# Group-norm centring moved from the attention output into the value weights, with the turned output taken from PSUM by the Scalar engine

A Trainium2 kernel in raw Bass, reviewed for correctness before it was run.

## The reference

~~~python
import numpy as np
import jax
import jax.numpy as jnp
def _softmax(x, axis=-1):
    return jax.nn.softmax(x, axis=axis)
def _gelu(x):
    return jax.nn.gelu(x, approximate=True)
def _silu(x):
    return jax.nn.silu(x)
def _sigmoid(x):
    return jax.nn.sigmoid(x)
def _layernorm(x, axis=-1, eps=1e-05):
    m = jnp.mean(x, axis=axis, keepdims=True)
    v = jnp.var(x, axis=axis, keepdims=True)
    return (x - m) / jnp.sqrt(v + eps)
def _scatter_add(tgt, idx, src, axis=0):
    return tgt.at[idx].add(src)
def _segment_sum(src, seg, n):
    return jax.ops.segment_sum(src, seg, n)
kernel_name = 'mk_macaron_d1_jaxref_r8_2306fb'
def setup_inputs(seed: int=0):
    np.random.seed(seed)
    _w = jnp.asarray
    def _L0_attn_setup():
        import jax, jax.numpy as jnp
        import numpy as np
        NHEADS = 16
        SCALE_BASE = 512.0
        EPS = 1e-05
        def _rotate_every_two(x):
            x1 = x[..., ::2]
            x2 = x[..., 1::2]
            return jnp.stack([-x2, x1], axis=-1).reshape(x.shape)
        def _xpos(x, offset=0):
            B, T, C = x.shape
            dim_scale = (jnp.arange(0, C, 2, dtype=jnp.float32) + 0.4 * C) / (1.4 * C)
            pos = jnp.arange(offset, offset + T, dtype=jnp.float32)
            scale = dim_scale[None, :] ** (pos[:, None] / SCALE_BASE)
            inv_freq = 1.0 / 10000.0 ** (jnp.arange(0, C, 2, dtype=jnp.float32) / C)
            sinusoid = pos[:, None] * inv_freq[None, :]
            sin = jnp.repeat(jnp.sin(sinusoid) * scale, 2, axis=-1)
            cos = jnp.repeat(jnp.cos(sinusoid) * scale, 2, axis=-1)
            return x * cos[None] + _rotate_every_two(x) * sin[None]
        def _decay_mask(H, T, dtype):
            gamma = 1.0 - 2.0 ** (-5.0 - jnp.arange(H, dtype=jnp.float32))
            idx = jnp.arange(T)
            diff = idx[:, None] - idx[None, :]
            exp = jnp.where(diff >= 0, diff, 0).astype(jnp.float32)
            mask = jnp.where(diff[None] >= 0, gamma[:, None, None] ** exp[None], 0.0)
            return (mask.astype(dtype), gamma)
        key = jax.random.key(seed)
        ks = jax.random.split(key, 4)
        B, T, C = (4, 128, 256)
        s = 0.02
        return {'x': jax.random.normal(ks[0], (B, T, C), dtype=jnp.float32), 'w_qkv': jax.random.normal(ks[1], (C, 3 * C), dtype=jnp.float32) * s, 'w_g': jax.random.normal(ks[2], (C, C), dtype=jnp.float32) * s, 'w_proj': jax.random.normal(ks[3], (C, C), dtype=jnp.float32) * s, 'gn_weight': jnp.ones((C,), dtype=jnp.float32), 'gn_bias': jnp.zeros((C,), dtype=jnp.float32)}
    _L0_attn_in = _L0_attn_setup()
    def _L0_ffn_setup():
        import jax, jax.numpy as jnp
        import numpy as np
        B, S, H, I = (1, 64, 256, 768)
        def _quantized_matmul(x, w, scale):
            wq = w.astype(jnp.float8_e4m3fn).astype(x.dtype)
            y = jnp.einsum('bsi,io->bso', x, wq)
            return y * scale
        key = jax.random.key(seed)
        ks = jax.random.split(key, 7)
        return {'x': jax.random.normal(ks[0], (B, S, H), dtype=jnp.float32), 'gate_w': jax.random.normal(ks[1], (H, I), dtype=jnp.float32) * 0.02, 'up_w': jax.random.normal(ks[2], (H, I), dtype=jnp.float32) * 0.02, 'down_w': jax.random.normal(ks[3], (I, H), dtype=jnp.float32) * 0.02, 'gate_scale': jax.random.uniform(ks[4], (I,), dtype=jnp.float32, minval=0.5, maxval=1.5), 'up_scale': jax.random.uniform(ks[5], (I,), dtype=jnp.float32, minval=0.5, maxval=1.5), 'down_scale': jax.random.uniform(ks[6], (H,), dtype=jnp.float32, minval=0.5, maxval=1.5)}
    _L0_ffn_in = _L0_ffn_setup()
    _d = {'L0_attn_x': _L0_attn_in['x'], 'L0_attn_w_qkv': _L0_attn_in['w_qkv'], 'L0_attn_w_g': _L0_attn_in['w_g'], 'L0_attn_w_proj': _L0_attn_in['w_proj'], 'L0_attn_gn_weight': _L0_attn_in['gn_weight'], 'L0_attn_gn_bias': _L0_attn_in['gn_bias'], 'L0_ffn_gate_w': _L0_ffn_in['gate_w'], 'L0_ffn_up_w': _L0_ffn_in['up_w'], 'L0_ffn_down_w': _L0_ffn_in['down_w'], 'L0_ffn_gate_scale': _L0_ffn_in['gate_scale'], 'L0_ffn_up_scale': _L0_ffn_in['up_scale'], 'L0_ffn_down_scale': _L0_ffn_in['down_scale']}
    _x0 = _d['L0_attn_x']
    _d['L0_attn_x'] = jax.random.normal(jax.random.fold_in(jax.random.key(seed), 1), (1, 1024, 256), dtype=_x0.dtype)
    del _x0
    return _d
def reference(L0_attn_x, L0_attn_w_qkv, L0_attn_w_g, L0_attn_w_proj, L0_attn_gn_weight, L0_attn_gn_bias, L0_ffn_gate_w, L0_ffn_up_w, L0_ffn_down_w, L0_ffn_gate_scale, L0_ffn_up_scale, L0_ffn_down_scale):
    def _L0_attn_ref(x, w_qkv, w_g, w_proj, gn_weight, gn_bias):
        import jax, jax.numpy as jnp
        import numpy as np
        NHEADS = 16
        SCALE_BASE = 512.0
        EPS = 1e-05
        def _rotate_every_two(x):
            x1 = x[..., ::2]
            x2 = x[..., 1::2]
            return jnp.stack([-x2, x1], axis=-1).reshape(x.shape)
        def _xpos(x, offset=0):
            B, T, C = x.shape
            dim_scale = (jnp.arange(0, C, 2, dtype=jnp.float32) + 0.4 * C) / (1.4 * C)
            pos = jnp.arange(offset, offset + T, dtype=jnp.float32)
            scale = dim_scale[None, :] ** (pos[:, None] / SCALE_BASE)
            inv_freq = 1.0 / 10000.0 ** (jnp.arange(0, C, 2, dtype=jnp.float32) / C)
            sinusoid = pos[:, None] * inv_freq[None, :]
            sin = jnp.repeat(jnp.sin(sinusoid) * scale, 2, axis=-1)
            cos = jnp.repeat(jnp.cos(sinusoid) * scale, 2, axis=-1)
            return x * cos[None] + _rotate_every_two(x) * sin[None]
        def _decay_mask(H, T, dtype):
            gamma = 1.0 - 2.0 ** (-5.0 - jnp.arange(H, dtype=jnp.float32))
            idx = jnp.arange(T)
            diff = idx[:, None] - idx[None, :]
            exp = jnp.where(diff >= 0, diff, 0).astype(jnp.float32)
            mask = jnp.where(diff[None] >= 0, gamma[:, None, None] ** exp[None], 0.0)
            return (mask.astype(dtype), gamma)
        B, T, C = x.shape
        H = NHEADS
        D = C // H
        qkv = x @ w_qkv
        q, k, v = jnp.split(qkv, 3, axis=-1)
        q = _xpos(q, offset=0)
        k = _xpos(k, offset=0)
        q = q.reshape(B, T, H, D).transpose(0, 2, 1, 3)
        k = k.reshape(B, T, H, D).transpose(0, 2, 1, 3)
        v = v.reshape(B, T, H, D).transpose(0, 2, 1, 3)
        mask, _ = _decay_mask(H, T, x.dtype)
        scores = jnp.einsum('bhtd,bhsd->bhts', q, k) * D ** (-0.5)
        scores = scores * mask[None]
        y = jnp.einsum('bhts,bhsd->bhtd', scores, v)
        yg = y.transpose(0, 2, 1, 3).reshape(B * T, H, D)
        mu = jnp.mean(yg, axis=-1, keepdims=True)
        var = jnp.var(yg, axis=-1, keepdims=True)
        yn = (yg - mu) / jnp.sqrt(var + EPS)
        yn = yn.reshape(B * T, C) * gn_weight[None] + gn_bias[None]
        yn = yn.reshape(B, T, C)
        out = jax.nn.silu(x @ w_g) * yn
        return out @ w_proj
    def _L0_ffn_ref(x, gate_w, up_w, down_w, gate_scale, up_scale, down_scale):
        import jax, jax.numpy as jnp
        import numpy as np
        B, S, H, I = (1, 64, 256, 768)
        def _quantized_matmul(x, w, scale):
            wq = w.astype(jnp.float8_e4m3fn).astype(x.dtype)
            y = jnp.einsum('bsi,io->bso', x, wq)
            return y * scale
        gate = jax.nn.silu(_quantized_matmul(x, gate_w, gate_scale))
        up = _quantized_matmul(x, up_w, up_scale)
        fuse = gate * up
        return _quantized_matmul(fuse, down_w, down_scale)
    x = L0_attn_x
    x = x + 0.5 * _L0_ffn_ref(_layernorm(x, axis=-1), L0_ffn_gate_w, L0_ffn_up_w, L0_ffn_down_w, L0_ffn_gate_scale, L0_ffn_up_scale, L0_ffn_down_scale)
    x = x + _L0_attn_ref(_layernorm(x, axis=-1), L0_attn_w_qkv, L0_attn_w_g, L0_attn_w_proj, L0_attn_gn_weight, L0_attn_gn_bias)
    x = x + 0.5 * _L0_ffn_ref(_layernorm(x, axis=-1), L0_ffn_gate_w, L0_ffn_up_w, L0_ffn_down_w, L0_ffn_gate_scale, L0_ffn_up_scale, L0_ffn_down_scale)
    return x
_drawn_inputs = setup_inputs
def setup_inputs(seed=0):
    import zlib
    import numpy as np
    out = dict(_drawn_inputs(seed))
    spreads = {'L0_attn_gn_weight': (1.0, 0.6), 'L0_attn_gn_bias': (0.0, 0.8)}
    factors = {'L0_ffn_gate_scale': 5.296, 'L0_ffn_up_scale': 6.146, 'L0_ffn_down_scale': 5.964}
    for name, (base, spread) in spreads.items():
        noise = np.random.default_rng([zlib.crc32(name.encode()), seed]).standard_normal(out[name].shape)
        drawn = base * np.exp(spread * noise) if base else spread * noise
        out[name] = jnp.asarray(drawn.astype(out[name].dtype))
    for name, factor in factors.items():
        out[name] = (out[name] * factor).astype(out[name].dtype)
    return out
~~~

## The kernel before

This version passed the check below.

Parts that the change does not touch are left out, as marked.

~~~python
from contextlib import ExitStack
import numpy as np
import concourse.bass as bass
from concourse import mybir
F32, F32R, F16, U32 = mybir.dt.float32, mybir.dt.float32r, mybir.dt.float16, mybir.dt.uint32
ALU = mybir.AluOpType
ACT = mybir.ActivationFunctionType
AX = mybir.AxisListType
P = 128
T, C, I = 1024, 256, 768
H, D = 16, 16
NT = T // P
KC = C // P
NI = I // P
TH = 4
GT = TH * P
NG = NT // TH
HG = 4
EPS = 1e-5
EXP_BITS, HALF_BIT = 0x7F800000, 0x00400000
LIFT = 2.0 ** 20
GRID_MIN = 1.5 * 2.0 ** -6
W_SCALE = 1.125 * 2.0 ** 119
H_SCALE = 2.0 ** -90
F_SCALE = 2.0 ** -60
GRID_SLOTS = 3
X_ROOTS = 3
NORM_ON_ACT = [0, 1, 2, 3, 4, 5, 6, 7]
CUTS = [0, 128, 384, 768]
PIECES = [(m, a, b) for a, b in zip(CUTS, CUTS[1:]) for m in ("gate", "up")] + [("down", 0, 3), ("down", 3, 6)]
SUB_ON_POOL = [0, 1, 2, 4, 5, 6, 7]
# ... lines 32 to 34 left out
PRODUCTS = ([(g, i) for g in range(NG) for i in range(3)] + [(g, i) for g in range(NG) for i in range(3, NI)]
            + [(g, i) for g in range(NG, 2 * NG) for i in range(NI)])
PIECES_NEEDED = [2, 4, 4, 6, 6, 6]
REST_ON_POOL = [3, 4, 9, 10]
FUSE_SLOTS = 4
SG_SLOTS = 4
WARM_UP = 3
# ... lines 42 to 69 left out
def macaron(nc, x, w_qkv, w_g, w_proj, gn_w, gn_b, gate_w, up_w, down_w, gate_s, up_s, down_s,
            rotation_t, mask_t, out):
    with ExitStack() as ctx:
        def sb(name, shape, dt=F32):
            return ctx.enter_context(nc.sbuf_tensor(name, shape, dt))
        def sem(name):
            return ctx.enter_context(nc.semaphore(name))
# ... lines 77 to 81 left out
        wr = {m: sb(f"{m}_r", [P, KC * I], F32R) for m in ("gate", "up", "down")}
        wqkv = sb("wqkv", [P, KC, 3 * C])
        wg = sb("wg", [P, KC, C])
        wp = sb("wp", [P, KC, C])
# ... lines 86 to 95 left out
        h = sb("h", [P, TH, C])
        hh = sb("hh", [P, 2, KC, NG, GT], F32R)
        minus = sb("minus", [P, P], F32R)
        gact = sb("gact", [P, 2, GT])
        fuse = sb("fuse", [P, FUSE_SLOTS, GT])
        fhi = sb("fhi", [P, NG, NI, GT], F32R)
        flo = sb("flo", [P, NG, NI, GT], F32R)
        yd = sb("yd", [P, 2, C])
        h2 = sb("h2", [P, 2, KC, P])
        rc = sb("rc", [P, 2 * C])
        rs = sb("rs", [P, 2 * C])
        rot = sb("rot", [P, 2, 2 * C])
        qT = sb("qT", [P, 2, KC, P])
        qM = sb("qM", [P, KC, 2, P])
        kT = sb("kT", [P, KC, P])
        v2 = sb("v2", [P, 2, H, 2 * D])
        sc = sb("sc", [P, HG, KC, 2, P])
        kvm = sb("kvm", [P, KC, P])
        state = sb("state", [P, 2, KC, P])
        yT = sb("yT", [P, 2, KC, P])
        gsum = sb("gsum", [P, H])
        gd = sb("gd", [P, 2, C])
        gsq = sb("gsq", [P, C])
        gvar = sb("gvar", [P, H])
        gve = sb("gve", [P, H])
        grstd = sb("grstd", [P, 2, H])
        gn = sb("gn", [P, C])
        sg = sb("sg", [P, SG_SLOTS, KC, P])
        ga = sb("ga", [P, KC, P])
        go = sb("go", [P, KC, P])
        hhi, hlo = hh[:, 0], hh[:, 1]
        raws = {m: raw[:, i * KC * I:(i + 1) * KC * I] for i, m in enumerate(("gate", "up", "down"))}
        rotation = raw[:, 0:NT * 2 * C].rearrange("p (t c) -> p t c", t=NT)
        early = 2 * KC * I // (2 * C)
        ident, causal, own = msk[:, 0:P], msk[:, P:2 * P], msk[:, 2 * P:3 * P]
        gate_col, up_col = vec[:, 0:NI], vec[:, NI:2 * NI]
        gnw_col, gnb_col = vec[:, 2 * NI:2 * NI + KC], vec[:, 2 * NI + KC:2 * NI + 2 * KC]
        v_own = [v2[:, b].rearrange("p (a e) w -> p a (e w)", e=2).rearrange("p a (u w) -> p a u w", w=D)[:, :, 0::3]
                 for b in range(2)]
        def piece(base, q):
            m, a, b = PIECES[q]
# ... lines 137 to 143 left out
        bank = [ctx.enter_context(nc.psum_tensor(f"bank{i}", [P, 512], F32)) for i in range(8)]
# ... lines 145 to 149 left out
        b_qkT, b_turn = b_sc[0], b_sc[1]
        b_turned_y = [bank[7]] * (NT - 1) + [bank[5]]
        b_gn = [bank[7]] * (NT - 2) + [bank[6], bank[0]]
        x_in = [sem(f"x_in{n}") for n in range(3)]
        ident_in, mask_in, rows_in, ds_in = sem("ident_in"), sem("mask_in"), sem("rows_in"), sem("ds_in")
        raw_in = [sem(f"raw_in{q}") for q in range(len(PIECES))]
        wqkv_in, wg_in, wp_in, early_in, late_in, stored = (
            sem(n) for n in ("wqkv_in", "wg_in", "wp_in", "early_in", "late_in", "stored"))
        exp_done, clip_done, added, sub_dve, sub_pool, w_ready = (
            sem(n) for n in ("exp_done", "clip_done", "added", "sub_dve", "sub_pool", "w_ready"))
        shift_done, h_act, minus_done, high_taken = (sem(n) for n in ("shift_done", "h_act", "minus_done", "high_taken"))
        vec_turned, vec_done, ds_done, const_done, v_zero = (
            sem(n) for n in ("vec_turned", "vec_done", "ds_done", "const_done", "v_zero"))
        stats_done, aggr_done, ve_done, rstd_done, h_done, turned = (
            sem(n) for n in ("stats_done", "aggr_done", "ve_done", "rstd_done", "h_done", "turned"))
        hhi_done, hlo_done, gate_done, up_done, silu_done, fuse_done, fhi_done, flo_dve = (
            sem(n) for n in ("hhi_done", "hlo_done", "gate_done", "up_done", "silu_done", "fuse_done",
                             "fhi_done", "flo_dve"))
        flo_pool = sem("flo_pool")
        down_done, yd_done, x1_done, out_done = (sem(n) for n in ("down_done", "yd_done", "x1_done", "out_done"))
        h2_done, qk_done, rc_done, rs_done, rot_done, vg_done, v_done, sg_done = (
            sem(n) for n in ("h2_done", "qk_done", "rc_done", "rs_done", "rot_done", "vg_done", "v_done", "sg_done"))
        qk_turned, qk_copied, qT_copied = (sem(n) for n in ("qk_turned", "qk_copied", "qT_copied"))
        sc_done, sc_masked, y_done, kv_done, kvm_done, state_done = (
            sem(n) for n in ("sc_done", "sc_masked", "y_done", "kv_done", "kvm_done", "state_done"))
        yT_done, y_turned, gsum_done, gd_done, gsq_done, gvar_done, gve_done, grstd_done, gn_done = (
            sem(n) for n in ("yT_done", "y_turned", "gsum_done", "gd_done", "gsq_done", "gvar_done", "gve_done",
                             "grstd_done", "gn_done"))
        gn_turned, ga_done, go_done, proj_done, x2_done = (
            sem(n) for n in ("gn_turned", "ga_done", "go_done", "proj_done", "x2_done"))
        root_groups = ([(0, 2), (2, TH), (TH, NT)] + [(n, n + 1) for n in range(NT, 2 * NT)]
                       + [(2 * NT, 2 * NT + TH - 1), (2 * NT + TH - 1, 2 * NT + TH), (2 * NT + TH, 3 * NT - 2),
                          (3 * NT - 2, 3 * NT)])
        def roots_until(n):
            return next(i for i, (a, b) in enumerate(root_groups) if a <= n < b) + 1
        block = ctx.enter_context(nc.Block())
        @block.sync
        def _(sp):
            x_dram = x.rearrange("b (g t p) c -> (b g) p t c", g=NG, p=P)
            out_dram = out.rearrange("b (t p) c -> (b t) p c", p=P)
            w_dram = {"gate": gate_w.rearrange("(k p) n -> p k n", p=P), "up": up_w.rearrange("(k p) n -> p k n", p=P),
                      "down": down_w.rearrange("(k p) n -> p k n", p=P)}
            def load_piece(q):
                m, a, b = PIECES[q]
                src = w_dram[m][:, a:b, :] if m == "down" else w_dram[m][:, :, a:b]
                sp.dma_start(piece(raws[m], q), src).then_inc(raw_in[q], 16)
            sp.dma_start(xt[:, 0:2, :], x_dram[0][:, 0:2, :]).then_inc(x_in[0], 16)
# ... lines 197 to 205 left out
            sp.dma_start(ds[:, :], down_s.partition_broadcast(P)).then_inc(ds_in, 16)
            sp.dma_start(wqkv[:, :, :], w_qkv.rearrange("(k p) n -> p k n", p=P)).then_inc(wqkv_in, 16)
            sp.dma_start(wg[:, :, :], w_g.rearrange("(k p) n -> p k n", p=P)).then_inc(wg_in, 16)
            sp.dma_start(wp[:, :, :], w_proj.rearrange("(k p) n -> p k n", p=P)).then_inc(wp_in, 16)
# ... lines 210 to 221 left out
        def _(pool):
# ... lines 223 to 226 left out
            def roots(i):
                a, b = root_groups[i]
                pool.wait_ge(aggr_done, b)
                pool.tensor_scalar(ve[:, a:b], mv[:, a:b, 1], EPS, None, ALU.add).then_inc(ve_done, 1)
                pool.wait_ge(ve_done, i + 1)
                pool.tensor_tensor(rstd[:, a:b], ve[:, a:b], neg_half[:, 0:b - a], ALU.pow).then_inc(rstd_done, 1)
# ... lines 233 to 237 left out
            def add_down(t):
                pool.wait_ge(yd_done, t + 1)
                pool.tensor_tensor(x1[:, t, :], yd[:, t % 2, :], xt[:, t, :], ALU.add).then_inc(x1_done, 1)
            def group_roots(c):
                pool.wait_ge(gvar_done, c + 1)
                if c >= 1:
                    pool.wait_ge(grstd_done, c)
                pool.tensor_scalar(gve[:, :], gvar[:, :], 1.0 / D, EPS, ALU.mult, ALU.add).then_inc(gve_done, 1)
                pool.wait_ge(gve_done, c + 1)
                if c >= 2:
                    pool.wait_ge(gn_done, c - 1)
                pool.tensor_tensor(grstd[:, c % 2], gve[:, :], neg_half[:, :], ALU.pow).then_inc(grstd_done, 1)
            def add_state(c):
                pool.wait_ge(kvm_done, c + 1)
                if c >= 2:
                    pool.wait_ge(state_done, c - 1)
                    pool.wait_ge(gn_done, c - 1)
                pool.wait_ge(y_done, c)
                pool.tensor_tensor(state[:, (c + 1) % 2], state[:, c % 2], kvm[:, :, :], ALU.add).then_inc(state_done, 1)
            pool.memset(neg_half[:, :], -0.5).then_inc(const_done, 1)
            pool.memset(v2[:, :, :, :], 0.0).then_inc(v_zero, 1)
# ... lines 259 to 303 left out
        def _(act):
            def to_weights(q):
                if q in SUB_ON_POOL:
                    act.wait_ge(sub_pool, subs(q + 1)[1])
                else:
                    act.wait_ge(sub_dve, subs(q + 1)[0])
                nc.scalar.activation(piece(wr[PIECES[q][0]][:, :], q), packed(grid, q), ACT.Copy,
                                     scale=W_SCALE).then_inc(w_ready, 1)
            def norm_act(n):
# ... lines 313 to 317 left out
            def negative_ident():
                act.wait_ge(ident_in, 16)
                nc.scalar.activation(minus[:, :], ident, ACT.Copy, scale=-1.0 / H_SCALE).then_inc(minus_done, 1)
            def low_h(g, k):
                act.wait_ge(high_taken, KC * (g // NG) + k + 1)
                if g >= NG:
                    act.wait_ge(up_done, NG * NI)
                nc.scalar.activation(hlo[:, k, g % NG, :], turn[g][k][:, :], ACT.Copy, scale=H_SCALE).then_inc(hlo_done, 1)
            def turned_vectors():
                act.wait_ge(vec_turned, 1)
                nc.scalar.activation(vec[:, 0:NI], bank[7][:, 0:NI], ACT.Copy, scale=1.0 / (W_SCALE * H_SCALE))
                nc.scalar.activation(vec[:, NI:2 * NI], bank[7][:, NI:2 * NI], ACT.Copy,
                                     scale=F_SCALE / (W_SCALE * H_SCALE))
                nc.scalar.activation(vec[:, 2 * NI:], bank[7][:, 2 * NI:2 * NI + 2 * KC], ACT.Copy).then_inc(vec_done, 1)
            def half_scale():
                act.wait_ge(ds_in, 16)
                nc.scalar.activation(ds[:, :], ds[:, :], ACT.Copy, scale=0.5 / (W_SCALE * F_SCALE)).then_inc(ds_done, 1)
            def split_h(g, k):
                act.wait_ge(turned, (g if g < NG else g + NG) * TH + TH)
                if g >= NG:
                    act.wait_ge(up_done, NG * NI)
                nc.scalar.activation(hhi[:, k, g % NG, :], turn[g][k][:, :], ACT.Copy, scale=H_SCALE).then_inc(hhi_done, 1)
            def silu(j):
                if j == 0:
# ... lines 342 to 348 left out
            def split_f(j):
# ... lines 350 to 352 left out
                g, i = PRODUCTS[j]
                nc.scalar.activation(fhi[:, g % NG, i, :], fuse[:, j % FUSE_SLOTS, :], ACT.Copy).then_inc(fhi_done, 1)
            def copy_h2(c):
                act.wait_ge(turned, NT + c + 1)
# ... lines 357 to 359 left out
                nc.scalar.activation(h2[:, c % 2, :, :], b_turn[:, 0:C].rearrange("p (k t) -> p k t", k=KC),
                                     ACT.Copy).then_inc(h2_done, 1)
            def copy_v(c):
                act.wait_ge(vg_done, c + 1)
# ... lines 364 to 368 left out
                nc.scalar.activation(v_own[c % 2], b_vg[:, 0:C].rearrange("p (a e w) -> p a e w", e=2, w=D),
                                     ACT.Copy).then_inc(v_done, 1)
                if c >= SG_SLOTS:
                    act.wait_ge(go_done, c - SG_SLOTS + 1)
                nc.scalar.activation(sg[:, c % SG_SLOTS, :, :], b_vg[:, C:2 * C].rearrange("p (k t) -> p k t", k=KC),
                                     ACT.Silu).then_inc(sg_done, 1)
            def copy_qk(c):
                act.wait_ge(qk_turned, c + 1)
                if c == 0:
                    act.wait_ge(mask_in, 16)
                if c >= 1:
                    act.wait_ge(sc_done, c)
                q_src, k_src = (b_qkT[:, a:a + C].rearrange("p (k t) -> p k t", k=KC) for a in (0, C))
                nc.scalar.activation(kT[:, :, :], k_src, ACT.Copy)
                for m in range(2):
                    last = nc.scalar.activation(qM[:, :, m, :], q_src, ACT.Copy, scale=msk[:, 3 * P + m:3 * P + m + 1])
                last.then_inc(qk_copied, 1)
                if c >= 2:
                    act.wait_ge(y_done, c - 1)
                nc.scalar.activation(qT[:, c % 2], q_src, ACT.Copy).then_inc(qT_copied, 1)
            def copy_y(c):
                act.wait_ge(y_done, c + 1)
                if c >= 2:
                    act.wait_ge(y_turned, c - 1)
                nc.scalar.activation(yT[:, c % 2, :, :], b_y.rearrange("p (k t) -> p k t", k=KC),
                                     ACT.Copy).then_inc(yT_done, 1)
            def square(c):
                act.wait_ge(gd_done, c + 1)
                if c >= 1:
                    act.wait_ge(gvar_done, c)
                nc.scalar.activation(gsq[:, :], gd[:, c % 2], ACT.Square).then_inc(gsq_done, 1)
            def affine(c):
                act.wait_ge(gn_turned, c + 1)
                if c >= 1:
                    act.wait_ge(go_done, c)
                for k in range(KC):
                    last = nc.scalar.activation(ga[:, k, :], b_gn[c][:, C + k * P:C + (k + 1) * P], ACT.Identity,
                                                scale=gnw_col[:, k:k + 1], bias=gnb_col[:, k:k + 1])
                last.then_inc(ga_done, 1)
            act.dma_start(ident, mask_t[:, 0:P]).then_inc(ident_in, 16)
            for src, at, n in ((gate_s, 0, NI), (up_s, NI, NI), (gn_w, 2 * NI, KC), (gn_b, 2 * NI + KC, KC)):
                act.dma_start(rows[at:at + n, :], src.rearrange("(i p) -> i p", p=P)).then_inc(rows_in, 16)
            act.wait_ge(const_done, 1)
            nc.scalar.activation(warm[:, :], neg_half[:, 0:1], ACT.Silu)
            norm_act(0)
            norm_act(1)
            turned_vectors()
            negative_ident()
            norm_act(2)
            norm_act(3)
            to_weights(0)
# ... lines 420 to 451 left out
            split_f(6)
            silu(9)
            split_f(7)
            silu(10)
            split_f(8)
            to_weights(7)
            split_f(9)
            split_f(10)
            silu(11)
            split_f(11)
            copy_h2(0)
            copy_v(0)
            copy_h2(1)
            copy_qk(0)
            copy_h2(2)
            copy_qk(1)
            copy_v(1)
            copy_y(0)
            copy_h2(3)
            copy_qk(2)
            copy_y(1)
            copy_v(2)
            for c in range(2, 5):
                square(c - 2)
                copy_h2(c + 2)
                copy_v(c + 1)
                affine(c - 2)
                copy_qk(c + 1)
                copy_y(c)
            square(3)
            copy_h2(7)
            copy_v(6)
            affine(3)
            copy_qk(6)
            square(4)
            copy_y(5)
            copy_qk(7)
            affine(4)
            copy_v(7)
            copy_y(6)
            c, j0 = NT - 1, NG * NI
            square(c - 2)
            split_h(2, 0)
            split_h(2, 1)
            low_h(2, 0)
            low_h(2, 1)
            square(c - 1)
            copy_y(c)
            square(c)
            silu(j0)
            affine(c - 2)
            silu(j0 + 1)
            affine(c - 1)
            silu(j0 + 2)
            split_f(j0)
            affine(c)
            silu(j0 + 3)
            split_f(j0 + 1)
            split_f(j0 + 2)
            silu(j0 + 4)
            split_h(3, 0)
            split_h(3, 1)
            silu(j0 + 5)
            split_f(j0 + 3)
            silu(j0 + 6)
            split_f(j0 + 4)
            split_f(j0 + 5)
            silu(j0 + 7)
            silu(j0 + 8)
# ... lines 521 to 530 left out
        def _(dve):
# ... lines 532 to 537 left out
            def grid_clip(q):
                dve.wait_ge(exp_done, q + 1)
                dve.tensor_scalar(packed(grid, q), packed(grid, q), GRID_MIN, LIFT, ALU.max, ALU.mult).then_inc(clip_done, 1)
            def grid_add(q):
                dve.wait_ge(clip_done, q + 1)
                w = piece(raws[PIECES[q][0]], q)
                dve.tensor_tensor(w, w, packed(grid, q), ALU.add).then_inc(added, 1)
            def subtract(q):
                dve.wait_ge(added, q + 1)
                dve.tensor_tensor(packed(grid, q), piece(raws[PIECES[q][0]], q), packed(grid, q),
                                  ALU.subtract).then_inc(sub_dve, 1)
            def shift_rows(g):
                a, b = root_groups[g]
                dve.wait_ge(rstd_done, g + 1)
                dve.scalar_tensor_tensor(out=shift[:, a:b], in0=mv[:, a:b, 0], scalar=-1.0, in1=rstd[:, a:b],
                                         op0=ALU.mult, op1=ALU.mult).then_inc(shift_done, 1)
            def tile_stats(n):
                if n < NT:
# ... lines 556 to 570 left out
            def norm_tile(n):
# ... lines 572 to 575 left out
                dve.tensor_scalar(h[:, n % TH, :], src[:, n % NT, :], mv[:, n, 0:1], rstd[:, n:n + 1],
                                  ALU.subtract, ALU.mult).then_inc(h_done, 1)
            def norm(a, b):
                for n in range(a, b):
                    norm_tile(n)
            def rest_h(g, k):
# ... lines 582 to 584 left out
                dve.scalar_tensor_tensor(out=hlo[:, k, g % NG, :], in0=turn[g][k][:, :], scalar=H_SCALE,
                                         in1=hhi[:, k, g % NG, :].bitcast(F32), op0=ALU.mult,
                                         op1=ALU.subtract).then_inc(hlo_done, 1)
            def fuse_up(j):
                dve.wait_ge(up_done, j + 1)
                dve.wait_ge(silu_done, j + 1)
                if j == 0:
                    dve.wait_ge(vec_done, 1)
                last = j - FUSE_SLOTS
                if last >= 0:
                    if last in REST_ON_POOL:
                        dve.wait_ge(flo_pool, rests(last + 1)[1])
                    else:
                        dve.wait_ge(flo_dve, rests(last + 1)[0])
                i = PRODUCTS[j][1]
                dve.scalar_tensor_tensor(out=fuse[:, j % FUSE_SLOTS, :], in0=pairs[j // (NG * NI)][j % 2][1][:, :], scalar=up_col[:, i:i + 1],
                                         in1=gact[:, j % 2, :], op0=ALU.mult, op1=ALU.mult).then_inc(fuse_done, 1)
            def rest_f(j):
                dve.wait_ge(fhi_done, j + 1)
# ... lines 604 to 608 left out
            def scale_down(d):
# ... lines 610 to 614 left out
                if d >= NT + 2:
                    dve.wait_ge(out_done, d - NT - 1)
                dve.tensor_tensor(yd[:, d % 2, :], downs[d][:, 0:C], ds[:, :], ALU.mult).then_inc(yd_done, 1)
            def add_down(d):
                dve.wait_ge(yd_done, d + 1)
                dve.tensor_tensor(xt[:, d - NT, :], yd[:, d % 2, :], x1[:, d - NT, :], ALU.add).then_inc(out_done, 1)
            def rotate_parts(c):
                dve.wait_ge(qk_done, c + 1)
# ... lines 623 to 629 left out
                for a, dst, done in ((0, rc, rc_done), (C, rs, rs_done)):
                    dve.tensor_tensor(dst[:, :].rearrange("p (i e) -> p i e", e=2), src,
                                      rotation[:, c, a:a + C].unsqueeze(2).to_broadcast([P, C, 2]), ALU.mult).then_inc(done, 1)
            def rotate(c):
                dve.wait_ge(rc_done, c + 1)
# ... lines 635 to 640 left out
                dve.tensor_tensor(ro[:, :, 0], rc2[:, :, 0], rs2[:, :, 1], ALU.subtract).then_inc(rot_done, 1)
                dve.tensor_tensor(ro[:, :, 1], rc2[:, :, 1], rs2[:, :, 0], ALU.add).then_inc(rot_done, 1)
            def mask_scores(c, r):
                dve.wait_ge(sc_done, c + 1)
                if c >= 1:
                    dve.wait_ge(y_done, c)
                dve.tensor_tensor(sc[:, r].rearrange("p k m t -> p (k m) t"),
                                  b_sc[r][:, :].rearrange("p (g t) -> p g t", t=P),
                                  causal.unsqueeze(1).to_broadcast([P, 2 * KC, P]), ALU.mult).then_inc(sc_masked, 1)
            def mask_kv(c):
                if c == 0:
                    dve.wait_ge(mask_in, 16)
                dve.wait_ge(kv_done, c + 1)
                if c >= 2:
                    dve.wait_ge(state_done, c - 1)
                dst = kvm[:, :, :] if c else state[:, 1]
                dve.tensor_tensor(dst, b_kv.rearrange("p (k d) -> p k d", k=KC),
                                  own.unsqueeze(1).to_broadcast([P, KC, P]), ALU.mult).then_inc(kvm_done, 1)
            def per_head(t):
                return t.rearrange("p (h d) -> p h d", h=H)
            def group_mean(c):
                dve.wait_ge(y_turned, c + 1)
                if c >= 1:
                    dve.wait_ge(gd_done, c)
                dve.tensor_reduce(gsum[:, :], per_head(b_turned_y[c][:, 0:C]), AX.X, ALU.add).then_inc(gsum_done, 1)
                dve.wait_ge(gsum_done, c + 1)
                if c >= 2:
                    dve.wait_ge(gn_done, c - 1)
                dve.scalar_tensor_tensor(out=per_head(gd[:, c % 2]), in0=gsum[:, :].unsqueeze(2).to_broadcast([P, H, D]),
                                         scalar=-1.0 / D, in1=per_head(b_turned_y[c][:, 0:C]),
                                         op0=ALU.mult, op1=ALU.add).then_inc(gd_done, 1)
            def group_var(c):
                dve.wait_ge(gsq_done, c + 1)
                if c >= 1:
                    dve.wait_ge(gve_done, c)
                dve.tensor_reduce(gvar[:, :], per_head(gsq[:, :]), AX.X, ALU.add).then_inc(gvar_done, 1)
            def group_norm(c):
                dve.wait_ge(grstd_done, c + 1)
                if c >= 1:
                    dve.wait_ge(gn_turned, c)
                dve.tensor_tensor(per_head(gn[:, :]), per_head(gd[:, c % 2]),
                                  grstd[:, c % 2].unsqueeze(2).to_broadcast([P, H, D]), ALU.mult).then_inc(gn_done, 1)
            def gated(c):
                dve.wait_ge(ga_done, c + 1)
                dve.wait_ge(sg_done, c + 1)
                if c >= 1:
                    dve.wait_ge(proj_done, c)
                dve.tensor_tensor(go[:, :, :], ga[:, :, :], sg[:, c % SG_SLOTS, :, :], ALU.mult).then_inc(go_done, 1)
            def add_proj(c):
                dve.wait_ge(proj_done, c + 1)
                dve.tensor_tensor(x1[:, c, :], b_gn[c][:, C:2 * C], x1[:, c, :], ALU.add).then_inc(x2_done, 1)
            tile_stats(0)
            tile_stats(1)
# ... lines 694 to 749 left out
            fuse_up(8)
            fuse_up(9)
            rest_f(6)
            rest_f(7)
            rest_f(8)
            fuse_up(10)
            scale_down(0)
            scale_down(1)
            tile_stats(NT)
            mean_var(NT)
            tile_stats(NT + 1)
            mean_var(NT + 1)
            norm_tile(NT)
            scale_down(2)
            fuse_up(11)
            scale_down(3)
            norm_tile(NT + 1)
            rest_f(11)
            tile_stats(NT + 2)
            mean_var(NT + 2)
            rotate_parts(0)
            scale_down(4)
            tile_stats(11)
            rotate(0)
            norm_tile(NT + 2)
            mean_var(11)
            norm_tile(11)
            scale_down(5)
            scale_down(6)
            rotate_parts(1)
            mask_scores(0, 0)
            mask_scores(0, 1)
            rotate(1)
            mask_scores(0, 2)
            mask_scores(0, 3)
            mask_kv(0)
            rotate_parts(2)
            rotate(2)
            mask_scores(1, 0)
            mask_scores(1, 1)
            scale_down(7)
            mask_scores(1, 2)
            mask_kv(1)
            group_mean(0)
            mask_scores(1, 3)
            tile_stats(12)
            mean_var(12)
            norm_tile(12)
            for c in range(2, 5):
                group_var(c - 2)
                rotate_parts(c + 1)
                mask_scores(c, 0)
                mask_scores(c, 1)
                rotate(c + 1)
                if c >= 3:
                    add_proj(c - 3)
                group_norm(c - 2)
                mask_kv(c)
                mask_scores(c, 2)
                mask_scores(c, 3)
                norm_stats(NT + c + 3, NT + c + 4)
                gated(c - 2)
                group_mean(c - 1)
                norm_tile(NT + c + 3)
            rotate_parts(6)
            group_var(3)
            mask_scores(5, 0)
            mask_scores(5, 1)
            tile_stats(16)
            mask_kv(5)
            rotate(6)
            mask_scores(5, 2)
            add_proj(2)
            group_norm(3)
            mask_scores(5, 3)
            tile_stats(17)
            rotate_parts(7)
            mean_var(16)
            group_mean(4)
            mean_var(17)
            tile_stats(18)
            gated(3)
            group_var(4)
            rotate(7)
            mask_scores(6, 0)
            mean_var(18)
            mask_scores(6, 1)
            mask_scores(6, 2)
            add_proj(3)
            mask_kv(6)
            group_norm(4)
            mask_scores(6, 3)
            tile_stats(19)
            norm_tile(16)
            mean_var(19)
            norm_tile(17)
            gated(4)
            norm_tile(18)
            group_mean(5)
            norm_tile(19)
            c, j0 = NT - 1, NG * NI
            mask_scores(c, 0)
            group_var(c - 2)
            mask_scores(c, 1)
            mask_scores(c, 2)
            mask_scores(c, 3)
            group_mean(c - 1)
            group_var(c - 1)
            add_proj(c - 3)
            group_norm(c - 2)
            group_mean(c)
            group_var(c)
            tile_stats(2 * NT + 4)
            group_norm(c - 1)
            mean_var(2 * NT + 4)
            gated(c - 2)
            fuse_up(j0)
            gated(c - 1)
            add_proj(c - 2)
            group_norm(c)
            fuse_up(j0 + 1)
            tile_stats(2 * NT + 5)
            rest_f(j0)
            mean_var(2 * NT + 5)
            gated(c)
            add_proj(c - 1)
            fuse_up(j0 + 2)
            tile_stats(2 * NT + 6)
            add_proj(c)
            tile_stats(2 * NT + 7)
            mean_var(2 * NT + 6)
# ... lines 881 to 924 left out
        def _(pe):
# ... lines 926 to 928 left out
            def turn_h(g):
# ... lines 930 to 935 left out
                if g == 3:
                    pe.wait_ge(gd_done, NT)
                    pe.wait_ge(x2_done, NT - 1)
                for t in range(TH):
# ... lines 940 to 968 left out
            def gate_up(j, parts=("gate", "up")):
# ... lines 970 to 976 left out
                for m in parts:
# ... lines 978 to 988 left out
                    mm.then_inc(gate_done if m == "gate" else up_done, 1)
            def down(d, first=0, last=NI):
                g, t = divmod(d, TH)
                n = products_until(g, last - 1)
                pe.wait_ge(flo_dve, rests(n)[0])
                pe.wait_ge(flo_pool, rests(n)[1])
                if d == 0:
                    pe.wait_ge(w_ready, len(PIECES) - 1 if last <= NI // 2 else len(PIECES))
                if first == 0:
                    if d == 1:
# ... lines 999 to 1001 left out
                    elif d == NT:
                        pe.wait_ge(gd_done, NT - 1)
                        pe.wait_ge(x2_done, NT - 2)
                    elif d == NT + 1:
                        pe.wait_ge(x2_done, NT)
                    elif d >= NT + 6:
                        pe.wait_ge(hlo_done, 2 * NG * KC)
                for i in range(first, last):
                    for half in (fhi, flo):
                        mm = pe.matmul(downs[d][:, 0:C], half[:, g % NG, i, t * P:(t + 1) * P],
                                       wr["down"][:, i * C:(i + 1) * C],
                                       start=(i == 0 and half is fhi), stop=(i == NI - 1 and half is flo))
                if last == NI:
                    mm.then_inc(down_done, 1)
            def turn_h2(c):
# ... lines 1017 to 1020 left out
                    pe.wait_ge(h2_done, 1)
                else:
                    pe.wait_ge(sc_masked, HG * (c - 2) + 2)
                for k in range(KC):
                    mm = pe.transpose(b_turn[:, k * P:(k + 1) * P], h[:, (NT + c) % TH, k * P:(k + 1) * P], ident)
                mm.then_inc(turned, 1)
            def project_qk(c):
                pe.wait_ge(h2_done, c + 1)
                if c == 0:
                    pe.wait_ge(wqkv_in, 16)
                    pe.wait_ge(hlo_done, KC * NG)
                else:
                    pe.wait_ge(rc_done, c)
                    pe.wait_ge(rs_done, c)
                for k in range(KC):
                    mm = pe.matmul(b_qk[:, :], h2[:, c % 2, k, :], wqkv[:, k, 0:2 * C], start=(k == 0), stop=(k == KC - 1))
                mm.then_inc(qk_done, 1)
            def project_vg(c):
                pe.wait_ge(h2_done, c + 1)
                if c == 0:
                    pe.wait_ge(wqkv_in, 16)
                    pe.wait_ge(wg_in, 16)
                    pe.wait_ge(silu_done, NG * NI)
                else:
                    pe.wait_ge(sg_done, c)
                for k in range(KC):
                    pe.matmul(b_vg[:, 0:C], h2[:, c % 2, k, :], wqkv[:, k, 2 * C:3 * C], start=(k == 0), stop=(k == KC - 1))
                for m in range(KC):
                    for k in range(KC):
                        mm = pe.matmul(b_vg[:, C + m * P:C + (m + 1) * P], wg[:, k, m * P:(m + 1) * P],
                                       h2[:, c % 2, k, :], start=(k == 0), stop=(k == KC - 1))
                mm.then_inc(vg_done, 1)
            def turn_qk(c):
                pe.wait_ge(rot_done, 2 * (c + 1))
                if c == 0:
                    pe.wait_ge(fuse_done, NG * NI)
                else:
                    pe.wait_ge(sc_masked, HG * (c - 1) + 1)
                for a in range(2 * KC):
                    mm = pe.transpose(b_qkT[:, a * P:(a + 1) * P], rot[:, c % 2, a * P:(a + 1) * P], ident)
                mm.then_inc(qk_turned, 1)
# ... lines 1062 to 1076 left out
            def values(c):
# ... lines 1078 to 1080 left out
                if c >= 1:
                    pe.wait_ge(yT_done, c)
                    pe.wait_ge(qT_copied, c + 1)
                if c >= 2:
# ... lines 1085 to 1098 left out
            def update_state(c):
# ... lines 1100 to 1103 left out
                else:
                    pe.wait_ge(yT_done, c)
                    pe.wait_ge(kvm_done, c)
                for k in range(KC):
# ... lines 1108 to 1110 left out
            def turn_y(c):
                pe.wait_ge(yT_done, c + 1)
                if c == 0:
                    pe.wait_ge(yd_done, NT)
                elif c == NT - 1:
                    pe.wait_ge(sc_masked, HG * NT)
                elif c == NT - 2:
                    pe.wait_ge(gd_done, c)
                    pe.wait_ge(ga_done, c - 1)
                    pe.wait_ge(x2_done, c - 2)
# ... lines 1121 to 1124 left out
                for k in range(KC):
                    mm = pe.transpose(b_turned_y[c][:, k * P:(k + 1) * P], yT[:, c % 2, k, :], ident)
                mm.then_inc(y_turned, 1)
            def turn_gn(c):
                pe.wait_ge(gn_done, c + 1)
                if c == NT - 1:
                    pe.wait_ge(yT_done, NT)
                elif c == NT - 2:
                    pe.wait_ge(sc_masked, HG * NT)
                elif c >= 1:
                    pe.wait_ge(x2_done, c)
                pe.wait_ge(gd_done, NT - 1 if c >= NT - 3 else c + 1)
                for k in range(KC):
                    mm = pe.transpose(b_gn[c][:, C + k * P:C + (k + 1) * P], gn[:, k * P:(k + 1) * P], ident)
                mm.then_inc(gn_turned, 1)
            def project_out(c):
                pe.wait_ge(go_done, c + 1)
                if c == 0:
                    pe.wait_ge(wp_in, 16)
                pe.wait_ge(gd_done, NT - 1 if c >= NT - 4 else c + 2)
                pe.wait_ge(ga_done, c + 1)
                for k in range(KC):
# ... lines 1147 to 1296 left out
_INS = ["L0_attn_x", "L0_attn_w_qkv", "L0_attn_w_g", "L0_attn_w_proj", "L0_attn_gn_weight", "L0_attn_gn_bias",
        "L0_ffn_gate_w", "L0_ffn_up_w", "L0_ffn_down_w", "L0_ffn_gate_scale", "L0_ffn_up_scale", "L0_ffn_down_scale"]
def kernel(**inputs):
# ... lines 1300 to 1305 left out
    for name, a in given.items():
        arrays[f"in_{name}"] = a
        args.append(nc.dram_tensor(f"in_{name}", a.shape, mybir.dt.from_np(a.dtype), kind="ExternalInput").ap())
    out = nc.dram_tensor("out", (1, T, C), F32, kind="ExternalOutput").ap()
# ... lines 1310 to 1313 left out
~~~

## The change

The per-head mean over D of the attention output is linear in the values, so the change subtracts each head's mean from the value columns of `wqkv` once, in `center_values`. The output then arrives already centred, and the per-tile `group_mean` on the Vector engine disappears. In its place `take_y` on the Scalar engine reads the turned output from PSUM twice: `Square` into `gsq` for the variance, then a copy into `gd` for the normalisation. This takes a reduction and an elementwise pass per tile off the Vector engine.

~~~diff
--- before.py
+++ after.py
@@ -112,9 +112,9 @@
         sc = sb("sc", [P, HG, KC, 2, P])
         kvm = sb("kvm", [P, KC, P])
         state = sb("state", [P, 2, KC, P])
         yT = sb("yT", [P, 2, KC, P])
-        gsum = sb("gsum", [P, H])
+        wsum = sb("wsum", [P, KC, H])
         gd = sb("gd", [P, 2, C])
         gsq = sb("gsq", [P, C])
         gvar = sb("gvar", [P, H])
         gve = sb("gve", [P, H])
@@ -171,10 +171,10 @@
             sem(n) for n in ("h2_done", "qk_done", "rc_done", "rs_done", "rot_done", "vg_done", "v_done", "sg_done"))
         qk_turned, qk_copied, qT_copied = (sem(n) for n in ("qk_turned", "qk_copied", "qT_copied"))
         sc_done, sc_masked, y_done, kv_done, kvm_done, state_done = (
             sem(n) for n in ("sc_done", "sc_masked", "y_done", "kv_done", "kvm_done", "state_done"))
-        yT_done, y_turned, gsum_done, gd_done, gsq_done, gvar_done, gve_done, grstd_done, gn_done = (
-            sem(n) for n in ("yT_done", "y_turned", "gsum_done", "gd_done", "gsq_done", "gvar_done", "gve_done",
+        yT_done, y_turned, wsum_done, wv_done, gd_done, gsq_done, gvar_done, gve_done, grstd_done, gn_done = (
+            sem(n) for n in ("yT_done", "y_turned", "wsum_done", "wv_done", "gd_done", "gsq_done", "gvar_done", "gve_done",
                              "grstd_done", "gn_done"))
         gn_turned, ga_done, go_done, proj_done, x2_done = (
             sem(n) for n in ("gn_turned", "ga_done", "go_done", "proj_done", "x2_done"))
         root_groups = ([(0, 2), (2, TH), (TH, NT)] + [(n, n + 1) for n in range(NT, 2 * NT)]
@@ -391,13 +391,16 @@
                 if c >= 2:
                     act.wait_ge(y_turned, c - 1)
                 nc.scalar.activation(yT[:, c % 2, :, :], b_y.rearrange("p (k t) -> p k t", k=KC),
                                      ACT.Copy).then_inc(yT_done, 1)
-            def square(c):
-                act.wait_ge(gd_done, c + 1)
+            def take_y(c):
+                act.wait_ge(y_turned, c + 1)
                 if c >= 1:
                     act.wait_ge(gvar_done, c)
-                nc.scalar.activation(gsq[:, :], gd[:, c % 2], ACT.Square).then_inc(gsq_done, 1)
+                nc.scalar.activation(gsq[:, :], b_turned_y[c][:, 0:C], ACT.Square).then_inc(gsq_done, 1)
+                if c >= 2:
+                    act.wait_ge(gn_done, c - 1)
+                nc.scalar.activation(gd[:, c % 2], b_turned_y[c][:, 0:C], ACT.Copy).then_inc(gd_done, 1)
             def affine(c):
                 act.wait_ge(gn_turned, c + 1)
                 if c >= 1:
                     act.wait_ge(go_done, c)
@@ -468,37 +471,37 @@
             copy_v(1)
             copy_y(0)
             copy_h2(3)
             copy_qk(2)
+            take_y(0)
             copy_y(1)
             copy_v(2)
             for c in range(2, 5):
-                square(c - 2)
                 copy_h2(c + 2)
                 copy_v(c + 1)
                 affine(c - 2)
                 copy_qk(c + 1)
+                take_y(c - 1)
                 copy_y(c)
-            square(3)
             copy_h2(7)
             copy_v(6)
             affine(3)
             copy_qk(6)
-            square(4)
+            take_y(4)
             copy_y(5)
             copy_qk(7)
             affine(4)
             copy_v(7)
             copy_y(6)
             c, j0 = NT - 1, NG * NI
-            square(c - 2)
+            take_y(c - 2)
             split_h(2, 0)
             split_h(2, 1)
             low_h(2, 0)
             low_h(2, 1)
-            square(c - 1)
+            take_y(c - 1)
             copy_y(c)
-            square(c)
+            take_y(c)
             silu(j0)
             affine(c - 2)
             silu(j0 + 1)
             affine(c - 1)
@@ -657,19 +660,17 @@
                 dve.tensor_tensor(dst, b_kv.rearrange("p (k d) -> p k d", k=KC),
                                   own.unsqueeze(1).to_broadcast([P, KC, P]), ALU.mult).then_inc(kvm_done, 1)
             def per_head(t):
                 return t.rearrange("p (h d) -> p h d", h=H)
-            def group_mean(c):
-                dve.wait_ge(y_turned, c + 1)
-                if c >= 1:
-                    dve.wait_ge(gd_done, c)
-                dve.tensor_reduce(gsum[:, :], per_head(b_turned_y[c][:, 0:C]), AX.X, ALU.add).then_inc(gsum_done, 1)
-                dve.wait_ge(gsum_done, c + 1)
-                if c >= 2:
-                    dve.wait_ge(gn_done, c - 1)
-                dve.scalar_tensor_tensor(out=per_head(gd[:, c % 2]), in0=gsum[:, :].unsqueeze(2).to_broadcast([P, H, D]),
-                                         scalar=-1.0 / D, in1=per_head(b_turned_y[c][:, 0:C]),
-                                         op0=ALU.mult, op1=ALU.add).then_inc(gd_done, 1)
+            def center_values():
+                wv = wqkv[:, :, 2 * C:3 * C].rearrange("p k (h d) -> p k h d", h=H)
+                dve.wait_ge(wqkv_in, 16)
+                dve.tensor_reduce(wsum[:, :, :], wv, AX.X, ALU.add).then_inc(wsum_done, 1)
+                dve.wait_ge(wsum_done, 1)
+                for k in range(KC):
+                    last = dve.scalar_tensor_tensor(out=wv[:, k], in0=wsum[:, k].unsqueeze(2).to_broadcast([P, H, D]),
+                                                    scalar=-1.0 / D, in1=wv[:, k], op0=ALU.mult, op1=ALU.add)
+                last.then_inc(wv_done, 1)
             def group_var(c):
                 dve.wait_ge(gsq_done, c + 1)
                 if c >= 1:
                     dve.wait_ge(gve_done, c)
@@ -766,8 +767,9 @@
             norm_tile(NT + 1)
             rest_f(11)
             tile_stats(NT + 2)
             mean_var(NT + 2)
+            center_values()
             rotate_parts(0)
             scale_down(4)
             tile_stats(11)
             rotate(0)
@@ -789,9 +791,8 @@
             mask_scores(1, 1)
             scale_down(7)
             mask_scores(1, 2)
             mask_kv(1)
-            group_mean(0)
             mask_scores(1, 3)
             tile_stats(12)
             mean_var(12)
             norm_tile(12)
@@ -808,9 +809,8 @@
                 mask_scores(c, 2)
                 mask_scores(c, 3)
                 norm_stats(NT + c + 3, NT + c + 4)
                 gated(c - 2)
-                group_mean(c - 1)
                 norm_tile(NT + c + 3)
             rotate_parts(6)
             group_var(3)
             mask_scores(5, 0)
@@ -824,9 +824,8 @@
             mask_scores(5, 3)
             tile_stats(17)
             rotate_parts(7)
             mean_var(16)
-            group_mean(4)
             mean_var(17)
             tile_stats(18)
             gated(3)
             group_var(4)
@@ -844,21 +843,18 @@
             mean_var(19)
             norm_tile(17)
             gated(4)
             norm_tile(18)
-            group_mean(5)
             norm_tile(19)
             c, j0 = NT - 1, NG * NI
             mask_scores(c, 0)
             group_var(c - 2)
             mask_scores(c, 1)
             mask_scores(c, 2)
             mask_scores(c, 3)
-            group_mean(c - 1)
             group_var(c - 1)
             add_proj(c - 3)
             group_norm(c - 2)
-            group_mean(c)
             group_var(c)
             tile_stats(2 * NT + 4)
             group_norm(c - 1)
             mean_var(2 * NT + 4)
@@ -1037,9 +1033,9 @@
                 mm.then_inc(qk_done, 1)
             def project_vg(c):
                 pe.wait_ge(h2_done, c + 1)
                 if c == 0:
-                    pe.wait_ge(wqkv_in, 16)
+                    pe.wait_ge(wv_done, 1)
                     pe.wait_ge(wg_in, 16)
                     pe.wait_ge(silu_done, NG * NI)
                 else:
                     pe.wait_ge(sg_done, c)
~~~

## The check

The check is the build for the chip, then a run in the instruction-level simulator with its race detector on. The run must end, and the outputs must be finite and agree with the reference within bounds. The ways it can end:

A. it passes
B. a data race: two accesses to the same memory (SBUF, PSUM or DRAM) that nothing orders, a PSUM bank conflict among them
C. a semaphore race: a wait that different increments can meet, or an increment or clear that is not ordered with a wait and can change what the wait sees
D. deadlock or hang: instructions wait on each other for ever, whether the build finds the cycle, the simulator stops, or the run times out
E. NaN or inf turns up in an output or on the way
F. wrong values: finite, but they differ from the reference by more than the check allows
G. a read of memory that was never written or still holds another tile's data, or an access out of bounds
H. the build refuses the kernel: no space, an operand or instruction that the hardware rules do not allow, or a check of the builder such as low-precision accumulation
I. the chip stops the program with an error

## The review, before the run

**Algebra and numerics.** The mean over d of y is the scores times the mean over d of v, and the running state is linear in v too. Centred value weights therefore give centred y, and `gvar/D` is the variance. All of this is fp32. Safe.

**`center_values`.** It waits `wqkv_in`, reduces into `wsum`, and waits `wsum_done` before the two in-place updates. `project_vg(0)` waits `wv_done`. `project_qk` reads columns 0:2C, disjoint from the written 2C:3C. Shapes [P,KC,H,D] to [P,KC,H] agree. The extra SBUF is 64 bytes per partition. Safe.

**Deadlock by the new wait.** `project_vg(0)` now needs the Vector engine past `scale_down(3)` and `rest_f(11)`. It already waits for `copy_h2(0)`, which ACT runs after `split_f(11)`. Only a PE order with `project_vg(0)` ahead of `down(3)` would hang, which is unlikely.

**`gsq`.** One buffer: `take_y(c)` waits `gvar_done` c, and `group_var` waits `gsq_done` c+1. Safe.

**`gd`, write after read.** Two slots; `take_y(c)` waits `gn_done` c-1, so `group_norm(c-2)` has finished. Safe.

**PSUM bank 7.** ACT now reads columns 0:C where DVE did. `gd_done` rises after the second read, so PE's existing `gd_done` waits still cover both reads. `add_proj` on DVE reads the same bank. `project_out(c)` waits `gd_done` c+2 up to c = 3 and 7 from c = 4, and `turn_gn(c)` waits `x2_done` c for c = 1 to 5, so the two readers are kept apart. `turn_y(6)` waits `x2_done` 4. For bank 5, `turn_h(3)` waits `gd_done` 8. Safe as far as shown.

**ACT order.** `take_y` runs for 0, then 1 to 3, 4, 5, 6, 7: eight increments each of `gsq_done` and `gd_done`. In the loop, `take_y(c-1)` needs `affine(c-2)` and `copy_y(c-1)`, both earlier on ACT. No cycle found.

**`gd`, read after write: the least trusted place.** `group_norm(c)` reads `gd[:, c % 2]` but waits only `grstd_done` c+1 and `gn_turned` c. Before the change DVE wrote `gd` itself, and `square` read `gd` before raising `gsq_done`, so the variance chain implied `gd`. Now the chain is `gsq_done`, `gvar_done`, `gve_done`, `grstd_done`. It starts at the Square, and the Copy into `gd` is issued after that. Nothing in this chain waits for the Copy.

Other paths must close it, trip by trip:
- c = 1 to 4: `add_proj(c-1)` runs before `group_norm(c)`. Its `project_out(c-1)` waits `gd_done` c+1. Ordered.
- c = 5: `add_proj(4)`, whose `project_out(4)` waits `gd_done` 7. Ordered.
- c = 6: `gn_turned` 6 comes from `turn_gn(5)`, which waits `gd_done` 7. Ordered.
- c = 7: `gated(5)` waits `ga_done` 6; `affine(5)` follows `take_y(7)` on ACT. Ordered.
- c = 0: the loop is at c = 2, and `if c >= 3` skips `add_proj`. There is no `gn_turned` wait either.

For c = 0 the remaining DVE waits include these:
- `gsq_done` 1 is the Square itself.
- `qk_done` 4 rests on `copy_h2(3)`.
- `sc_done` 3 rests on `copy_qk(2)`.
- `y_done` 2 rests on `values(1)`, which needs `yT_done` 1 and `qT_copied` 2.

Every one of those ACT operations precedes `take_y(0)`. `turn_y(1)` would wait for the copy, but the bank-7 waits imply it follows `turn_gn(0)`, which needs `group_norm(0)`. `values(2)` needs scores masked after `group_norm(0)`. Only an `update_state(2)` or `project_vg(3)` placed ahead of `scores(2)` or `project_qk(3)` in the unseen PE list could order it by accident. ACT copies qk(2) before y(1) and v(2), which argues against that.

The ACT write of `gd[:, 0]` and the DVE read in `group_norm(0)` therefore look unordered. In time the copy almost surely lands first, so values would be right. The race detector should still object.

Chances: A 22%, B 68%, C 1%, D 4%, E 1%, F 2%, G 1%, H 1%, I 0%.

Forecast: B

## The result

The version failed with a data race.

~~~text
RaceCondition: Single-core race (core 0)
READ(gd) without proper synchronization with prior op WRITE(gd) which is Activation instruction #80, but this READ is only synchronized with Activation instructions through #79.
Prior Instruction I-433 : ACT Activation out=[dt.float32@gd_set:[[512, 128], [1, 256]]] in=[dt.float32@bank7_set:[[512, 128], [1, 256]], 0, 1, 0] func=ActivationFunctionType.Copy  update:S[gd_done]++1
Current Instruction I-987 : DVE TensorTensor wait:S[grstd_done]>=1 out=[dt.float32@gn_set:[[256, 128], [1, 256]]] in=[dt.float32@gd_set:[[512, 128], [1, 256]], dt.float32@grstd_set:[[32, 128], [1, 16], [0, 16]]] op=AluOpType.mult  update:S[gn_done]++1
~~~

## The repair

A later version passed the same check. Against the failing version:

~~~diff
--- before.py
+++ after.py
@@ -671,18 +671,19 @@
                                                     scalar=-1.0 / D, in1=wv[:, k], op0=ALU.mult, op1=ALU.add)
                 last.then_inc(wv_done, 1)
             def group_var(c):
                 dve.wait_ge(gsq_done, c + 1)
                 if c >= 1:
                     dve.wait_ge(gve_done, c)
                 dve.tensor_reduce(gvar[:, :], per_head(gsq[:, :]), AX.X, ALU.add).then_inc(gvar_done, 1)
             def group_norm(c):
                 dve.wait_ge(grstd_done, c + 1)
+                dve.wait_ge(gd_done, c + 1)
                 if c >= 1:
                     dve.wait_ge(gn_turned, c)
                 dve.tensor_tensor(per_head(gn[:, :]), per_head(gd[:, c % 2]),
                                   grstd[:, c % 2].unsqueeze(2).to_broadcast([P, H, D]), ALU.mult).then_inc(gn_done, 1)
             def gated(c):
                 dve.wait_ge(ga_done, c + 1)
                 dve.wait_ge(sg_done, c + 1)
                 if c >= 1:
                     dve.wait_ge(proj_done, c)
~~~

## Why

**The lines.** `take_y(c)` issues two ACT instructions. The first is the Square into `gsq`, which raises `gsq_done`. The second is the Copy into `gd[:, c % 2]`, which raises `gd_done`. `group_norm(c)` on DVE reads `gd[:, c % 2]`, but it waits only `dve.wait_ge(grstd_done, c + 1)` and, from c = 1, `gn_turned`.

**What ordered it before.** `group_mean` on DVE wrote `gd` and raised `gd_done`. ACT's `square` waited for `gd_done` and read `gd` before it raised `gsq_done`. The chain `gsq_done`, `gvar_done`, `gve_done`, `grstd_done` therefore began after the write of `gd`. Once the Square reads PSUM instead, the chain still begins at the Square, but the write of `gd` now comes one ACT instruction later, outside the chain.

**How the message comes about.** The reader is a TensorTensor with `wait:S[grstd_done]>=1` and `update:S[gn_done]++1`. A wait for c + 1 = 1 makes it `group_norm(0)`. The writer is a Copy from bank 7 that updates `gd_done`. It must be the one in `take_y(0)`, because `take_y(2)`, the next writer of slot 0, waits `gn_done` 1, which `group_norm(0)` itself raises.

In `take_y(0)` neither conditional wait applies, and the Square immediately precedes the Copy. "only synchronized with Activation instructions through #79", with the Copy as #80, fits this exactly: everything DVE had waited for reached the Square and stopped there.

**Why trip 0.** The call stands in the loop at c = 2. `if c >= 3` skips `add_proj` there, and `if c >= 1` skips the `gn_turned` wait. From trip 1 on, an earlier wait covers the Copy indirectly. For example, `add_proj(0)` precedes `group_norm(1)`, and `project_out(0)` waits `gd_done` 2. By this reading trips 1 to 7 are covered by accident; no run isolates them.

**The repair.** One line is added: `dve.wait_ge(gd_done, c + 1)` in `group_norm`. Only the Copy in `take_y` raises `gd_done`, once per tile and in tile order on one engine. A value of c + 1 therefore means that the Copy for tile c has completed. This is a true dependency on the producer and cures the fault. It adds no cycle: the repaired version ran to the end.

Nothing else changes in the repair. `center_values`, the `wv_done` wait in `project_vg`, and the reads of the turned banks by ACT instead of DVE therefore do not fail the check by themselves. All of them are present in the version that passed.

**Another repair, not run.** Issuing the Copy before the Square would put the write of `gd` ahead of `gsq_done`. However, PE's `gd_done` waits before reusing the banks would then no longer cover the Square's read of PSUM, so those waits would have to move to `gsq_done`.

**Not settled.** The evidence does not show whether a wait at c = 0 alone would pass. It also does not show whether the failing version's output values would have been right, since the race is all that is reported.

## On a chip

The hazard is real, because the Trainium skill's architecture overview says that engines order themselves only through semaphores and that unsynchronised access to the same memory is a real hazard; nothing in `group_norm(0)` would hold DVE back if the Copy were late. By the code, harm is unlikely in time: the Copy directly follows the Square on ACT, while DVE must first pass a reduction, two Pool operations and several other DVE steps. No chip run is shown.

## The review in hindsight

The review named the cause and the letter. The deciding step was to ask what `gsq_done` still proves once its producer no longer reads `gd`: "It starts at the Square, and the Copy into `gd` is issued after that. Nothing in this chain waits for the Copy."

The second useful step was to test each trip for some other wait that closes the gap, rather than stop at the missing line. That singled out c = 0, where `if c >= 3` drops `add_proj` and `if c >= 1` drops `gn_turned`. The tool reported that very trip.

The remaining waits listed for c = 0 (`qk_done` 4, `sc_done` 3, `y_done` 2) rested partly on PE lines that are left out; the review said that an order in the unseen PE list could still close the gap by accident. The message bears it out: DVE was ordered with ACT only through the instruction before the Copy.

## What to carry to other kernels

When a buffer's writer moves to another engine, list every reader again and find the wait that proves the new write is complete; an old chain may have implied it only because an intermediate step used to read that buffer. When one function issues two instructions with two semaphores, a wait on the first says nothing about the second. Check the first trips separately, since guards such as `if c >= 1` remove waits that order later trips by accident.
